# A change to a kernel

A Trainium2 kernel in raw Bass for eight cores. Each change is traced through the code before it is run; then its result is given, and at the end why.

## The inputs

From the reference program:

~~~python
kernel_name = 'mk_sandwich_d1_jaxref_1024_01be95'
def setup_inputs(seed: int = 0):
    np.random.seed(seed)
    _w = jnp.asarray
    def _L0_attn_setup():
        import jax, jax.numpy as jnp
        import numpy as np
        key = jax.random.key(seed)
        k1, k2, k3 = jax.random.split(key, 3)
        N, S, D = (8, 2048, 1024)
        x = jax.random.normal(k1, (N, S, D), dtype=jnp.float32)
        std = np.sqrt(2.0 / D).astype(np.float32)
        w_lhs = jax.random.normal(k2, (1, 1, D), dtype=jnp.float32) * std
        w_rhs = jax.random.normal(k3, (1, 1, D), dtype=jnp.float32) * std
        return {'x': x, 'w_lhs': w_lhs, 'w_rhs': w_rhs}
    _L0_attn_in = _L0_attn_setup()
    def _L0_ffn_setup():
        import jax, jax.numpy as jnp
        import numpy as np
        N_EXPERTS = 8
        TOP_K = 2
        D_MODEL = 1024
        HIDDEN = 4096
        ROUTED_H = 1024
        BATCH, SEQ = (2, 4096)
        key = jax.random.key(seed)
        ks = jax.random.split(key, 8)
        std = 0.02
        return {'x': jax.random.normal(ks[0], (BATCH, SEQ, D_MODEL), dtype=jnp.float32), 'w12': std * jax.random.normal(ks[1], (N_EXPERTS, 2 * ROUTED_H, D_MODEL), dtype=jnp.float32), 'w3': std * jax.random.normal(ks[2], (N_EXPERTS, D_MODEL, ROUTED_H), dtype=jnp.float32), 'shared_w1': std * jax.random.normal(ks[3], (HIDDEN, D_MODEL), dtype=jnp.float32), 'shared_w2': std * jax.random.normal(ks[4], (HIDDEN, D_MODEL), dtype=jnp.float32), 'shared_w3': std * jax.random.normal(ks[5], (D_MODEL, HIDDEN), dtype=jnp.float32), 'router_w': std * jax.random.normal(ks[6], (N_EXPERTS, D_MODEL), dtype=jnp.float32), 'expert_bias': jnp.zeros((N_EXPERTS,), dtype=jnp.float32)}
    _L0_ffn_in = _L0_ffn_setup()
    _d = {
        "L0_attn_x": _L0_attn_in["x"],
        "L0_attn_w_lhs": _L0_attn_in["w_lhs"],
        "L0_attn_w_rhs": _L0_attn_in["w_rhs"],
        "L0_ffn_w12": _L0_ffn_in["w12"],
        "L0_ffn_w3": _L0_ffn_in["w3"],
        "L0_ffn_shared_w1": _L0_ffn_in["shared_w1"],
        "L0_ffn_shared_w2": _L0_ffn_in["shared_w2"],
        "L0_ffn_shared_w3": _L0_ffn_in["shared_w3"],
        "L0_ffn_router_w": _L0_ffn_in["router_w"],
        "L0_ffn_expert_bias": _L0_ffn_in["expert_bias"],
    }
    _x0 = _d["L0_attn_x"]
    _d["L0_attn_x"] = jax.random.normal(jax.random.fold_in(jax.random.key(seed), 1), (8, 2048, 1024), dtype=_x0.dtype)
    del _x0
    return _d
~~~

## The kernel

This version passes the check below. Parts that the changes do not touch are left out, as marked.

~~~python
import numpy as np
import concourse.bass as bass
import concourse.mybir as mybir
from concourse.bass_utils import run_bass_kernel_spmd
F32 = mybir.dt.float32
BF16 = mybir.dt.bfloat16
I32 = mybir.dt.int32
U32 = mybir.dt.uint32
AX = mybir.AxisListType.X
ALU = mybir.AluOpType
ACT = mybir.ActivationFunctionType
P = 128
D = 1024
NCD = D // P
H_SH = 4096
NEXP = 8
RH = 1024
EPS = 1e-5
KB = 1024
NT = 16
T = NT * P
S_PIECES = [3, 3, 3, 3, 3, 3, 3, 3, 3, 3, 2]
UNITS = [[(u, u % 2)] for u in range(9)] + [[(9, 1), (10, 2)]]
NSU = len(UNITS)
assert sum(S_PIECES) * P == H_SH
DG = D + 2 * NEXP
NB = 16
XS_BLOCKS = NEXP * NB + 2
YS_BLOCKS = 40
NR = 4
NCST = 2 * NR * NEXP + NB + NEXP
def _act_table_idx(nc, set_name):
    from concourse.hw_specs import get_activation_tables
    for idx, name in enumerate(get_activation_tables(nc.m.arch).keys()):
        if name == set_name:
            return idx
    raise KeyError(set_name)
def build_program():
    QB = 512
    NQB = T // QB
    QT_PER_B = QB // P
    nc = bass.Bass("TRN2", target_bir_lowering=False, dynamic_dma_scratch_size=8 * KB)
    x_d = nc.dram_tensor("x", [T, D], F32, kind="ExternalInput").ap()
    wl_d = nc.dram_tensor("wl", [P, NCD], F32, kind="ExternalInput").ap()
    wr_d = nc.dram_tensor("wr", [P, NCD], F32, kind="ExternalInput").ap()
    ws_d = [nc.dram_tensor(f"ws{u}", [P, n * 3 * KB], F32, kind="ExternalInput").ap()
            for u, n in enumerate(S_PIECES)]
    we_d = nc.dram_tensor("we", [2 * NEXP, P, 12 * KB], F32, kind="ExternalInput").ap()
    rwt_d = nc.dram_tensor("rwt", [P, NCD * NEXP], F32, kind="ExternalInput").ap()
    cst_d = nc.dram_tensor("cst", [P, 3 * P + NCST], F32, kind="ExternalInput").ap()
    x2s_d = nc.dram_tensor("x2s", [T, D], F32, kind="Internal").ap()
    xs_d = nc.dram_tensor("xs", [XS_BLOCKS * P, DG // 2], I32, kind="Internal").ap()
    ys_d = nc.dram_tensor("ys", [YS_BLOCKS * P, D], F32, kind="Internal").ap()
    out_d = nc.dram_tensor("out", [T, D], F32, kind="ExternalOutput").ap()
    ARENA_B = 215 * KB
    _arena = nc.alloc_sbuf_tensor("arena0", [P, ARENA_B], mybir.dt.uint8)
    SB_BASE = nc.lookup_mloc(_arena).addr
    def sb_at(name, shape, dtype, off):
        fb = int(np.prod(shape[1:])) * mybir.dt.size(dtype)
        assert 0 <= off and off + fb <= ARENA_B, (name, off)
        return nc.alloc_sbuf_tensor_at(name, shape, dtype, offset=SB_BASE + off)
    a_fm = sb_at("afm", [P, NCD, T], BF16, 0)
    n1_fm = sb_at("n1fm", [P, NCD, T], BF16, 32 * KB)
    n1_tm = [sb_at(f"n1tm{i}", [P, D], BF16, (68 + 2 * i) * KB) for i in range(NT)]
    P_T = [sb_at(f"pt{b}", [P, NT, QB], BF16, (100 + 16 * b) * KB) for b in range(NQB)]
    x_off = [164, 168, 172, 192, 148, 152, 156, 160]
    x_r = [sb_at(f"xr{b}", [P, D], F32, o * KB) for b, o in enumerate(x_off)]
    sq = [sb_at(f"sq{b}", [P, NCD, P], BF16, (176 + 2 * b) * KB) for b in range(2)]
    lnb = [sb_at(f"lnb{b}", [1, 512], F32, o * KB) for b, o in enumerate((180, 182))]
    negb_row = sb_at("negb", [1, T], BF16, 184 * KB)
    zrow = sb_at("zrow", [P, DG // 2], I32, 188 * KB)
    n2_t = sb_at("n2fm", [P, NCD, T], BF16, 0)
    n2_fm = [n2_t[:, c, :] for c in range(NCD)]
    x2t = [sb_at(f"x2t{b}", [P, D], F32, (176 + 4 * b) * KB) for b in range(2)]
    n2_off = [50 * KB + 2 * DG * b for b in range(8)] + [184 * KB, 184 * KB + 2 * DG]
    n2tm = [sb_at(f"n2tm{b}", [P, DG], BF16, o) for b, o in enumerate(n2_off)]
    NB2 = len(n2tm)
    s_off = [32 * KB, 50 * KB, 104 * KB]
    e_off = [68 * KB, 92 * KB]
    s_all = {(sl, n): sb_at(f"sall_{sl}_{n}", [P, n * 3, KB], BF16, s_off[sl])
             for unit in UNITS for p, sl in unit for n in [S_PIECES[p]]}
    s_w12 = {k: v[:, 0:2 * k[1], :].rearrange("p (n k) (c q) -> p n k c q", k=2, q=P) for k, v in s_all.items()}
    s_w3 = {k: v[:, 2 * k[1]:3 * k[1], :] for k, v in s_all.items()}
    e_all = [sb_at(f"eall_{h}", [P, 12, KB], BF16, e_off[h]) for h in range(2)]
    e_w12 = [e_all[h][:, 0:8, :].rearrange("p (k c2) (c1 q) -> p k (c2 c1) q", k=2, q=512) for h in range(2)]
    e_w3 = [e_all[h][:, 8:12, :] for h in range(2)]
    acc = [sb_at(f"acc{i}", [P, D], F32, (116 + 4 * i) * KB) for i in range(NT)]
    ffn_off = [180 * KB]
    def sb_ffn(name, shape, dtype):
        o = ffn_off[0]
        ffn_off[0] += (int(np.prod(shape[1:])) * mybir.dt.size(dtype) + 63) // 64 * 64
        return sb_at(name, shape, dtype, o)
    xT = sb_ffn("xT", [P, NCD, P], BF16)
    xst = sb_ffn("xst", [P, DG], BF16)
    G = sb_ffn("G", [P, D], BF16)
    GT = sb_ffn("GT", [P, NCD, P], BF16)
    sg = [sb_ffn(f"sg{b}", [P, 512], F32) for b in range(2)]
    ysb = sb_ffn("ysb", [P, D], F32)
    SG_off = ffn_off[0]
    SG = [[sb_ffn(f"SG{b}_{j}", [P, 512], BF16) for j in range(5)] for b in range(2)]
    SG_end = ffn_off[0]
    rprod, rhot = (sb_at(n, [P, P], F32, (193 * KB + i * 512)) for i, n in enumerate(("rprod", "rhot")))
    NX2 = 5
    x2r = [sb_at(f"x2r{b}", [P, D], F32, (68 + 4 * b) * KB) for b in range(NX2)]
    osb = [sb_at(f"osb{b}", [P, D], F32, (88 + 4 * b) * KB) for b in range(4)]
    pp = SG_off
    def sb_seq(name, shape, dtype):
        nonlocal pp
        t = sb_at(name, shape, dtype, pp)
        fb = int(np.prod(shape[1:])) * mybir.dt.size(dtype)
        pp += (fb + 63) // 64 * 64
        return t
    wlv = sb_seq("wlv", [P, NCD], F32)
    wrv = sb_seq("wrv", [P, NCD], F32)
    wprod = sb_seq("wprod", [P, NCD], F32)
    tinyv = sb_seq("tinyv", [P, 1], F32)
    mv1 = sb_seq("mv1", [P, 2 * NT], F32)
    ve1, r1, nm1 = (sb_seq(n, [P, NT], F32) for n in ("ve1", "r1", "nm1"))
    assert pp <= SG_end
    pp = SG_end
    mhalf = sb_seq("mhalf", [P, 1], F32)
    onesb = sb_seq("onesb", [P, P], BF16)
    idnb = sb_seq("idnb", [P, P], BF16)
    ltri = sb_seq("ltri", [P, P], BF16)
    rwt_sb = sb_seq("rwt", [P, NCD, NEXP], BF16)
    RC = NR * NEXP
    csts = sb_seq("csts", [P, NCST], F32)
    biasr, iotaE, thr, base0 = (csts[:, 0:RC], csts[:, RC:2 * RC], csts[:, 2 * RC:2 * RC + NB],
                                csts[:, 2 * RC + NB:NCST])
    sc, vsc, mx8, ixf, E1, E2, tmp, prod = (
        sb_seq(n, [P, RC], F32) for n in ("sc", "vsc", "mx8", "ixf", "E1", "E2", "tmp", "prod"))
    ix8 = sb_seq("ix8", [P, RC], U32)
    M = sb_seq("M", [P, RC], BF16)
    base, cnt8, nb8, inc8, st8, one8, delta = (
        sb_seq(n, [P, NEXP], F32) for n in ("base", "cnt8", "nb8", "inc8", "st8", "one8", "delta"))
    slot = [sb_seq(f"slot{k}", [P, NT], F32) for k in range(2)]
    eF = [sb_seq(f"eF{k}", [P, NT], F32) for k in range(2)]
    ysl = [sb_seq(f"ysl{k}", [P, NT], F32) for k in range(2)]
    idy = [sb_seq(f"idy{k}", [P, NT], U32) for k in range(2)]
    idx = [sb_seq(f"idx{k}", [P, NT], U32) for k in range(2)]
    gate = sb_seq("gate", [P, NEXP], F32)
    one1 = sb_seq("one1", [P, 1], F32)
    gs_i = sb_seq("gs_i", [P, NEXP], I32)
    ge_i = sb_seq("ge_i", [P, NEXP], I32)
    gap_i = sb_seq("gap_i", [P, NEXP], I32)
    shift = sb_seq("shift", [P, NT], F32)
    mvy, mv2 = (sb_seq(n, [P, 2 * NT], F32) for n in ("mvy", "mv2"))
    vey, ry, d2y, ve2, r2, nm2, den = (
        sb_seq(n, [P, NT], F32) for n in ("vey", "ry", "d2y", "ve2", "r2", "nm2", "den"))
    bns = [sb_seq(f"bns{b}", [P, 12], F32) for b in range(2)]
    mv, vpe, rstd, nmr, bnst = mv2, ve2, r2, nm2, bns
    assert pp <= ARENA_B, f"persist overflow {pp}"
    class Ps:
        def __init__(self):
            self.gs = []
        def alloc(self, name, shape, dtype=F32):
            g = nc.psum_tensor(name, shape, dtype)
            h = g.__enter__()
            self.gs.append(g)
            return h
        def close(self):
            for g in reversed(self.gs):
                g.__exit__(None, None, None)
            self.gs = []
    phB = Ps()
# ... lines 166 to 180 left out
    phE = Ps()
    for i in range(6):
        phE.alloc(f"pad{i}", [P, 512], F32)
    tps = phE.alloc("tps", [P, NCD, P], BF16)
    xps = phE.alloc("xps", [P, NCD, P], BF16)
    phE.close()
    sem_guards = []
    def mksem(name):
        g = nc.semaphore(name)
        h = g.__enter__()
        sem_guards.append(g)
        return h
    names = ("s_c s_w s_cg s_z x20 x21 "
             "pe act dve pool ws0 ws1 ws2 we0 we1 "
             "ya0 ya1 ya2 ya3 yk0 yk1 yk2 yk3 xr0 xr1 xr2 xr3 xr4 xr5 xr6 xr7 os0 os1 os2 os3 "
             "cr_ha cr_hb cr_h1a cr_h2a cr_h1b cr_h2b cr_sa cr_sb cr_tp cr_gt cr_o cr_of "
             "cr_xp cr_xT cr_xl cr_xf cr_y cr_ys").split()
    names += [f"xl{i}" for i in range(8)]
    names += [f"sct{i}" for i in range(len(n2tm))]
    S = {n: mksem(n) for n in names}
    cnt = {n: 0 for n in names}
    _sem_name = {id(S[n]): n for n in names}
    def inc(s, n=1):
        cnt[_sem_name[id(s)]] += n
        return cnt[_sem_name[id(s)]]
    def cur(s):
        return cnt[_sem_name[id(s)]]
    ops = {"sync": [], "gpsimd": [], "tensor": [], "scalar": [], "vector": []}
    def E(eng, fn, drain=False):
        ops[eng].append((fn, drain))
    def W(eng, s, v):
        E(eng, lambda e, s=s, v=v: e.wait_ge(s, v))
    def dma(eng, out_ap, in_ap, s):
        v = inc(s, 16)
        E(eng, lambda e, o=out_ap, i=in_ap, ss=s: e.dma_start(out=o, in_=i).then_inc(ss, 16))
        return v
    x_tiled = x_d.rearrange("(n p) d -> n p d", p=P)
    x2s_tiled = x2s_d.rearrange("(n p) d -> n p d", p=P)
    xs_z = xs_d.rearrange("(n p) d -> p n d", p=P)
    ys_z = ys_d.rearrange("(n p) (a d) -> p n a d", p=P, d=512)
    out_tiled = out_d.rearrange("(n p) d -> n p d", p=P)
    TBL_LNEXP = _act_table_idx(nc, "natural_log_exp_and_others")
    TBL_SIG = _act_table_idx(nc, "sigmoid_and_others")
    TBL_SILU = _act_table_idx(nc, "silu_and_others")
    def load_table(idx):
        E("scalar", lambda e, idx=idx: e.add_instruction(
            mybir.InstLoadActFuncSet(name=nc.get_next_instruction_name(),
                                     act_func_set_id=idx, ins=[], outs=[])))
    load_table(TBL_LNEXP)
    waited = {}
    def wt(eng, tok):
        if tok is None:
            return
        if tok[0] == "dec":
            E(eng, lambda e: e.wait_ge(S[tok[1]], tok[2]).then_inc(S[tok[1]], -tok[2]))
        elif tok[0] == "peek":
            W(eng, S[tok[1]], tok[2])
        elif waited.get((eng, tok[0]), 0) < tok[1]:
            waited[(eng, tok[0])] = tok[1]
            W(eng, S[tok[0]], tok[1])
    def put(eng, fn, sem, drain=False):
        v = inc(S[sem])
        E(eng, lambda e: fn(e).then_inc(S[sem], 1), drain)
        return (sem, v)
    def give(eng, fn, sem):
        E(eng, lambda e: fn(e).then_inc(S[sem], 1))
    def credit(eng, sem, n=1):
        E(eng, lambda e: e.sem_inc(S[sem], n))
    def mm(out, lhsT, rhs, start, stop):
        return lambda e: e.matmul(out, lhsT, rhs, start=start, stop=stop, skip_group_check=True)
    def load(eng, out, in_, sem):
        return (sem, dma(eng, out, in_, S[sem]))
    def load_s_piece(p):
        n, sl = S_PIECES[p], slot_of[p]
        dma("gpsimd", s_all[sl, n][:, 0:2 * n, :],
            ws_d[p][:, 0:n * 2 * KB].rearrange("p (a b) -> p a b", b=KB), S[f"ws{sl}"])
        dma("gpsimd", s_all[sl, n][:, 2 * n:3 * n, :],
            ws_d[p][:, n * 2 * KB:n * 3 * KB].rearrange("p (a b) -> p a b", b=KB), S[f"ws{sl}"])
        s_loaded[p] = (f"ws{sl}", cur(S[f"ws{sl}"]))
    def load_e_half(k, h):
        for q in range(3):
            dma("gpsimd", e_all[h][:, 4 * q:4 * q + 4, :],
                we_d[2 * k + h, :, 4 * q * KB:(4 * q + 4) * KB].rearrange("p (a b) -> p a b", b=KB),
                S[f"we{h}"])
        e_loaded[(k, h)] = (f"we{h}", cur(S[f"we{h}"]))
    s_loaded, e_loaded = {}, {}
    slot_of = {p: sl for unit in UNITS for p, sl in unit}
    tiles_of = [[(p, sl, j) for p, sl in unit for j in range(S_PIECES[p])] for unit in UNITS]
    def V(fn, drain=True):
        E("vector", fn, drain)
    NXB = len(x_r)
    x_free, x_tok = {}, {}
    def x_load(n, buf):
        wt("sync", x_free.get(buf))
        x_tok[n] = load("sync", x_r[buf][:], x_tiled[n % NT], f"xl{buf}")
# ... lines 276 to 294 left out
    def moments(src, i, mv_):
        b = i % 2
        V(lambda e: e.bn_stats(bns[b][:, 0:6], src[:, 0:512]), False)
        V(lambda e: e.bn_stats(bns[b][:, 6:12], src[:, 512:1024]))
        V(lambda e: e.bn_aggr(mv_[:, 2 * i:2 * i + 2], bns[b][:]))
    def rsqrt(i, r_, ve_, tok):
        wt("gpsimd", tok)
        return put("gpsimd", lambda e: e.tensor_tensor(r_[:, i:i + 1], ve_[:, i:i + 1], mhalf[:], ALU.pow), "pool")
# ... lines 303 to 307 left out
    mm_s = [None]
    def tile(i):
        return slice(i * P, (i + 1) * P)
    def ln1_stats(i):
        wt("vector", x_tok[i])
        moments(x_r[i % NXB], i, mv1)
        t = put("vector", lambda e: e.tensor_scalar(
            ve1[:, i:i + 1], mv1[:, 2 * i + 1:2 * i + 2], float(EPS), None, ALU.add), "dve")
        r1_tok[i] = rsqrt(i, r1, ve1, t)
    def ln1_apply(i):
        wt("vector", r1_tok[i])
        t = put("vector", lambda e: e.tensor_scalar(
            nm1[:, i:i + 1], mv1[:, 2 * i:2 * i + 1], r1[:, i:i + 1], -1.0, ALU.mult, ALU.mult), "dve")
        wt("scalar", x_tok[i])
        wt("scalar", t)
        n1_tok[i] = x_free[i % NXB] = put("scalar", lambda e: e.activation(
            n1_tm[i][:], x_r[i % NXB][:], ACT.Identity, bias=nm1[:, i:i + 1], scale=r1[:, i:i + 1]), "act")
        if i + NXB < NT:
            x_load(i + NXB, i % NXB)
    def ln1_T(i):
        wt("tensor", n1_tok[i])
        wt("tensor", n1f_tok.get(i - 2))
        for c in range(NCD):
            f = lambda e, c=c: e.transpose(tp[i % 2][:, c, :], n1_tm[i][:, c * P:(c + 1) * P], idnb[:])
            if c == NCD - 1:
                tp_tok[i] = put("tensor", f, "pe")
            else:
                E("tensor", f)
    def ln1_fm(i):
        wt("scalar", tp_tok[i])
        n1f_tok[i] = put("scalar", lambda e: e.activation(n1_fm[:, :, tile(i)], tp[i % 2][:], ACT.Copy), "act")
    def ln1_a(i):
        if i == 0:
            wt("vector", w_tok)
            V(lambda e: e.tensor_mul(wprod[:], wlv[:], wrv[:]))
        wt("vector", n1f_tok[i])
        af_tok[i] = put("vector", lambda e: e.tensor_tensor(
            a_fm[:, :, tile(i)], n1_fm[:, :, tile(i)],
            wprod[:].rearrange("p (c o) -> p c o", o=1).to_broadcast([P, NCD, P]), ALU.mult), "dve")
        wt("gpsimd", af_tok[i])
        wt("gpsimd", brow_tok.get(i - 2))
        sq_tok[i] = put("gpsimd", lambda e: e.tensor_tensor(
            sq[i % 2][:], a_fm[:, :, tile(i)], a_fm[:, :, tile(i)], ALU.mult), "pool")
    def ln1_bound(i):
# ... lines 352 to 365 left out
        brow_free[blk] = put("scalar", lambda e: e.activation(
            row[:], brow[blk % 2][:], ACT.Ln, bias=tinyv[0:1, :]), "act", drain=True)
        t = put("scalar", lambda e: e.activation(row[:], row[:], ACT.Exp, scale=0.5), "act")
        wt("vector", t)
        negb_tok[blk] = lnb_free[blk] = put("vector", lambda e: e.tensor_scalar(
            negb_row[:, blk * QB:(blk + 1) * QB], row[:], -32.0, None, ALU.mult), "dve")
    def scores(b, it):
        k = ng[0] % 4
        ng[0] += 1
        q = slice(b * QB, (b + 1) * QB)
        wt("tensor", n1f_tok[QT_PER_B * b + QT_PER_B - 1])
        wt("tensor", af_tok[it])
        wt("tensor", stp_free.get(k))
        for c in range(NCD):
            E("tensor", mm(stp[k][:], a_fm[:, c, tile(it)], n1_fm[:, c, q], c == 0, False))
        wt("tensor", negb_tok[b])
        mm_s[0] = put("tensor", mm(stp[k][:], onesb[0:1, :], negb_row[:, q], False, True), "pe")
        to_exp.append((b, it, k, mm_s[0]))
    to_exp = []
    def exps():
        while to_exp:
            exp1(*to_exp.pop(0))
    def exp1(b, it, k, tok):
        wt("scalar", tok)
        exp_tok[b] = stp_free[k] = put("scalar", lambda e: e.activation(P_T[b][:, it, :], stp[k][:], ACT.Exp), "act")
    ready = []
    for s in range(NT + 3):
# ... lines 393 to 401 left out
            ln1_a(s - 2)
        i = s - 3
        if i >= 0:
            ln1_bound(i)
            ready += [(b, i) for b in range(NQB) if QT_PER_B * b + QT_PER_B - 1 < i]
            if i % QT_PER_B == QT_PER_B - 1:
                ready += [(i // QT_PER_B, it) for it in range(i + 1)]
        for _ in range(2):
            if ready:
                scores(*ready.pop(0))
        if s == NT - 1:
            wt("sync", z_tok)
            for z in range(XS_BLOCKS // 13):
                dma("sync", xs_z[:, z * 13:(z + 1) * 13, :],
                    zrow[:].rearrange("p (o d) -> p o d", o=1).to_broadcast([P, 13, DG // 2]), S["s_z"])
            for z in range(24, YS_BLOCKS):
                dma("sync", ys_z[:, z], zrow[:, 0:512].bitcast(F32).rearrange("p (a d) -> p a d", a=1).to_broadcast([P, 2, 512]),
                    S["s_z"])
    exps()
    for g in ready:
        scores(*g)
        exps()
    z_done = ("s_z", cur(S["s_z"]))
    av_tok, den_tok, y_free, ry_tok, r2_tok, x2_tok, n2a_tok, tp2_tok, n2_tok, logit_tok = (
        {}, {}, {}, {}, {}, {}, {}, {}, {}, {})
    def av(g):
        b, s = g // QT_PER_B, g % QT_PER_B
# ... lines 429 to 442 left out
    def y1(g):
        o = g % 2
        s = slice(g, g + 1)
        wt("vector", av_tok[g])
        V(lambda e: e.tensor_copy(den[:, s], denp[o][:]), False)
        moments(avp[o], g, mvy)
        V(lambda e: e.scalar_tensor_tensor(d2y[:, s], den[:, s], float(EPS), den[:, s], ALU.mult, ALU.mult))
        t = put("vector", lambda e: e.tensor_add(vey[:, s], d2y[:, s], mvy[:, 2 * g + 1:2 * g + 2]), "dve")
        ry_tok[g] = rsqrt(g, ry, vey, t)
    def y2(g):
# ... lines 453 to 458 left out
        y_free[g] = x_free[g % 4] = put("vector", lambda e: e.scalar_tensor_tensor(
            x2t[o][:], avp[o][:], ry[:, s], x_r[g % 4][:], ALU.mult, ALU.add), "dve")
        V(lambda e: e.tensor_scalar(
            shift[:, s], mvy[:, 2 * g:2 * g + 1], ry[:, s], -1.0, ALU.mult, ALU.mult))
        moments(x2t[o], g, mv2)
        t = put("vector", lambda e: e.tensor_scalar(
            ve2[:, s], mv2[:, 2 * g + 1:2 * g + 2], float(EPS), None, ALU.add), "dve")
        r2_tok[g] = rsqrt(g, r2, ve2, t)
        wt("sync", y_free[g])
# ... lines 468 to 470 left out
    def n2a(g):
        o = g % 2
        s = slice(g, g + 1)
        wt("vector", r2_tok[g])
        t = put("vector", lambda e: e.tensor_scalar(
            nm2[:, s], mv2[:, 2 * g:2 * g + 1], r2[:, s], -1.0, ALU.mult, ALU.mult), "dve")
        wt("scalar", t)
        buf = g % NB2
        wt("scalar", buf_free.get(buf))
        n2a_tok[g] = put("scalar", lambda e: e.activation(
            n2tm[buf][:, 0:D], x2t[o][:], ACT.Identity, bias=nm2[:, s], scale=r2[:, s]), "act")
    def n2t(g):
        wt("tensor", n2a_tok[g])
        wt("tensor", n2_tok.get(g - 1))
        for c in range(NCD):
            f = lambda e, c=c: e.transpose(tp2[:, c, :], n2tm[g % NB2][:, c * P:(c + 1) * P], idnb[:])
            if c == NCD - 1:
                tp2_tok[g] = put("tensor", f, "pe")
            else:
                E("tensor", f)
        wt("vector", tp2_tok[g])
        n2_tok[g] = put("vector", lambda e: e.tensor_copy(n2_t[:, :, tile(g)], tp2[:]), "dve")
    def logits(g):
        wt("tensor", n2_tok[g])
        wt("tensor", pos_free.get(g // NR - 1))
        for c in range(NCD):
            f = mm(logit[:, (g % NR) * NEXP:(g % NR + 1) * NEXP], n2_fm[c][:, tile(g)], rwt_sb[:, c, :], c == 0, c == NCD - 1)
            if c == NCD - 1:
                logit_tok[g] = put("tensor", f, "pe")
            else:
                E("tensor", f)
    pos_free, pos_tok, idx_tok, sct, buf_free, M_tok = {}, {}, {}, {}, {}, {}
    RPOS = 128
    def e3(t, n=NEXP):
        return t[:].rearrange("p (i e) -> p i e", e=n)
    def over(t, n):
        return t[:].rearrange("p (o e) -> p o e", o=1).to_broadcast([P, n, NEXP])
# ... lines 508 to 546 left out
    def route_b(q):
        cols = slice(NR * q, NR * q + NR)
        wt("vector", pos_tok[q])
        V(lambda e: e.tensor_tensor(
            e3(tmp), logit[:, RPOS:RPOS + RC].rearrange("p (i e) -> p i e", e=NEXP), over(base, NR), ALU.add))
        pos_free[q] = put("vector", lambda e: e.tensor_add(
            base[:], base[:], logit[:, RPOS + RC:RPOS + RC + NEXP]), "dve")
        for k, Ek in enumerate((E1, E2)):
            V(lambda e, Ek=Ek: e.tensor_mul(prod[:], Ek[:], tmp[:]))
            V(lambda e, k=k: e.reduce_sum(slot[k][:, cols], e3(prod), axis=AX))
            idx_tok[q] = put("vector", lambda e, k=k: e.tensor_copy(idx[k][:, cols], slot[k][:, cols]), "dve")
    def scatter(i):
        b = i % NB2
        wt("gpsimd", idx_tok[i // NR])
        wt("gpsimd", n2a_tok[i])
        wt("gpsimd", z_done)
        for k in range(2):
            v = inc(S[f"sct{b}"], 16)
            E("gpsimd", lambda e, k=k: e.indirect_dma_start(
                out=xs_d[:, :], out_offset=bass.IndirectOffsetOnAxis(ap=idx[k][:, i:i + 1], axis=0),
                in_=n2tm[b][:].bitcast(I32), in_offset=None).then_inc(S[f"sct{b}"], 16))
        sct[i] = buf_free[b] = (f"sct{b}", v)
    for g in range(4):
# ... lines 570 to 575 left out
    for g in range(NT):
        av(g)
        y1(g)
        if g >= 1:
            n2a(g - 1)
        if g >= 6 and (g - 6) % NR == 0:
            for i in range(g - 6, g - 6 + NR):
                logits(i)
        if g >= 2:
            n2t(g - 2)
        y2(g)
        q, s = divmod(g - 6, NR)
        if q >= 0 and s == 0:
            route_a(q)
# ... lines 590 to 593 left out
        if g >= 8:
            scatter(g - 8)
    load_table(TBL_SILU)
    def n2_turn(g):
        if g == NT - 2:
            n2a(NT - 1)
        n2t(g)
        if g == NT - 1:
            for i in range(NT - NR, NT):
                logits(i)
    wt("gpsimd", av_tok[NT - 1])
    load_e_half(0, 0)
    load_e_half(0, 1)
    BT, BX = 2, 3
    pair_free = [y_free[NT - 2], y_free[NT - 1]]
    bank_free = [None] * 4
    grp = [0]
    bank_i = [0]
    banks = [0, 1]
    SG_free = [None, None]
    nblk = [0]
    state = {}
    e_done = {}
    rel = []
    hooks = []
    post = {"u": None}
    def p1(u, tb, j, mid=None):
        pr = grp[0] % 2
        grp[0] += 1
# ... lines 623 to 631 left out
        for k in range(2):
# ... lines 633 to 638 left out
            if k == 0:
# ... lines 640 to 646 left out
                rel_act.clear()
                if mid is not None:
                    mid()
        wt("vector", ta)
        wt("vector", toks[1])
        wt("vector", SG_free[b])
        tv = put("vector", lambda e: e.tensor_mul(SG[b][j][:], sg[pr][:], hp[pr][1][:]), "dve")
        pair_free[pr] = tv
        last_p1[0] = toks[1]
# ... lines 656 to 659 left out
    add_tok = {}
    last_p1 = [None]
    def p2(u, tb, b, ready):
        tiles = tiles_of[u]
        wt("tensor", ready)
        for tt in range(4):
            ti = tb * 4 + tt
            for h in range(2):
# ... lines 668 to 686 left out
                if u == 0:
                    bank_free[k] = put("vector", lambda e, a=a, k=k: e.tensor_copy(a, ob[k][:]), "dve")
                else:
                    bank_free[k] = put("vector", lambda e, a=a, k=k: e.tensor_add(a, a, ob[k][:]), "dve")
                add_tok[(u, ti)] = bank_free[k]
            if u == NSU - 1 and tb < 3:
                hooks.append(lambda ti=ti: final_stats(ti))
            elif u == NSU - 1:
                final_stats(ti)
        SG_free[b] = t
        return t
    regs = {}
    for eng, et in (("tensor", nc.tensor), ("scalar", nc.scalar), ("vector", nc.vector), ("sync", nc.sync)):
        regs[eng] = [nc.alloc_register(et.engine, f"{n}_{eng}") for n in ("blo", "bhi")]
    def load_regs(eng, lo_ap, hi_ap):
        wt(eng, state["tab"])
        lo, hi = regs[eng]
        E(eng, lambda e: e.reg_load(lo, lo_ap))
        E(eng, lambda e: e.reg_load(hi, hi_ap))
    def loop(eng, body):
        keep = ops[eng]
        ops[eng] = inner = []
        reg = {}
        body(lambda: reg["i"])
        ops[eng] = keep
        lo, hi = regs[eng]
        def f(e):
            with e.If_lt(lo, hi):
                with e.Fori(lo, hi) as i:
                    i.min_val, i.max_val = 0, 38
                    reg["i"] = i
                    for fn, dr in inner:
                        fn(e)
                        if dr:
                            e.drain()
        E(eng, f)
    def e_h(half, which):
        for c in range(NCD):
            f = mm(hp[half][which][:], xT[:, c, :], e_w12[half][:, which, c, :], c == 0, c == NCD - 1)
            if c == NCD - 1:
                give("tensor", f, f"cr_h{which + 1}{'ab'[half]}")
            else:
                E("tensor", f)
    def e_T():
        wt("tensor", ("dec", "cr_hb", 1))
        for j in range(NCD):
            f = lambda e, j=j: e.transpose(tps[:, j, :], G[:, j * P:(j + 1) * P], idnb[:])
            if j == NCD - 1:
                give("tensor", f, "cr_tp")
            else:
                E("tensor", f)
    def e_X():
        wt("tensor", ("dec", "cr_xl", 16))
        for c in range(NCD):
            f = lambda e, c=c: e.transpose(xps[:, c, :], xst[:, c * P:(c + 1) * P], idnb[:])
            if c == NCD - 1:
                give("tensor", f, "cr_xp")
            else:
                E("tensor", f)
    def e_S2():
        wt("tensor", ("dec", "cr_gt", 1))
        wt("tensor", ("dec", "cr_of", 1))
        for h in range(2):
            for j in range(NCD):
                f = mm(ob[h][:], GT[:, j, :], e_w3[j // 4][:, j % 4, h * 512:(h + 1) * 512],
                       j == 0, j == NCD - 1)
                if j == NCD - 1:
                    give("tensor", f, "cr_o")
                else:
                    E("tensor", f)
    def act_h(half):
        wt("scalar", ("dec", f"cr_h1{'ab'[half]}", 1))
        give("scalar", lambda e: e.activation(sg[half][:], hp[half][0][:], ACT.Silu), f"cr_s{'ab'[half]}")
    def act_out():
        wt("scalar", ("dec", "cr_o", 1))
        wt("scalar", ("dec", "cr_ys", 16))
        give("scalar", lambda e: e.activation(ysb[:, 0:512], ob[0][:], ACT.Copy), "cr_y")
        wt("scalar", ("dec", "cr_o", 1))
        give("scalar", lambda e: e.activation(ysb[:, 512:1024], ob[1][:], ACT.Copy), "cr_y")
    def dve_h(half, k):
        ab = "ab"[half]
        wt("vector", ("dec", f"cr_s{ab}", 1))
        wt("vector", ("dec", f"cr_h2{ab}", 1))
        give("vector", lambda e: e.scalar_tensor_tensor(
            G[:, half * 512:(half + 1) * 512], sg[half][:], gate[:, k:k + 1], hp[half][1][:], ALU.mult, ALU.mult),
             f"cr_h{ab}")
    def dve_T():
        wt("vector", ("dec", "cr_tp", 1))
        give("vector", lambda e: e.tensor_copy(GT[:], tps[:]), "cr_gt")
    def dve_X():
        wt("vector", ("dec", "cr_xp", 1))
        V(lambda e: e.drain(), False)
        V(lambda e: e.tensor_copy(gate[:], xst[:, D:DG].bitcast(F32)))
        credit("vector", "cr_xf")
        give("vector", lambda e: e.tensor_copy(xT[:], xps[:]), "cr_xT")
    def expert(k, pending):
        for eng in ("tensor", "scalar", "vector"):
            load_regs(eng, gs_i[0:1, k:k + 1], ge_i[0:1, k:k + 1])
            E(eng, lambda e, eng=eng: e.reg_add(regs[eng][0], regs[eng][0], 1))
        wt("tensor", e_loaded[(k, 0)])
        wt("tensor", ("dec", "cr_xT", 1))
        wt("tensor", pair_free[0])
        e_h(0, 0)
        e_h(0, 1)
        act_h(0)
        dve_h(0, k)
        if pending is not None:
            pending()
        wt("tensor", e_loaded[(k, 1)])
        wt("tensor", pair_free[1])
        e_h(1, 0)
        e_h(1, 1)
        act_h(1)
        dve_h(1, k)
        wt("tensor", bank_free[BX])
        e_X()
        dve_X()
        for b in (BT, 0, 1):
            wt("tensor", bank_free[b])
        credit("tensor", "cr_of")
        def pe_turn(i):
            wt("tensor", ("dec", "cr_xT", 1))
            wt("tensor", ("dec", "cr_ha", 1))
            e_h(0, 0)
            e_T()
            e_h(0, 1)
            e_h(1, 0)
            e_h(1, 1)
            e_X()
            e_S2()
        def act_turn(i):
            act_h(0)
            act_h(1)
            act_out()
        def dve_turn(i):
            dve_T()
            dve_h(0, k)
            dve_h(1, k)
            dve_X()
        loop("tensor", pe_turn)
        loop("scalar", act_turn)
        loop("vector", dve_turn)
        pair_free[0], pair_free[1] = ("dec", "cr_ha", 1), None
        bank_free[0], bank_free[1] = ("dec", "cr_of", 1), None
        bank_free[BT], bank_free[BX] = None, ("peek", "cr_xT", 1)
        grp[0] = 0
        bank_i[0] = 0
    def expert_mid():
        e_T()
        dve_T()
    def expert_end(k):
        e_S2()
        act_out()
        rel.append(lambda t: e_done.__setitem__(k, t))
        rel_act.append(lambda t: e_done.__setitem__((k, "act"), t))
    def r_last():
        load_table(TBL_SIG)
        route_a(NT // NR - 1)
        load_table(TBL_SILU)
        credit("scalar", "cr_ys", 16)
    def r_blocks():
        bank_free[BT] = pos_free[NT // NR - 1]
        bank_free[BX] = n2_tok[NT - 1]
        V(lambda e: e.drain(), False)
        V(lambda e: e.tensor_sub(cnt8[:], base[:], base0))
        V(lambda e: e.tensor_tensor(
            rprod[:].rearrange("p (e k) -> p e k", k=NB),
            cnt8[:].rearrange("p (e o) -> p e o", o=1).to_broadcast([P, NEXP, NB]),
            thr.rearrange("p (o k) -> p o k", o=1).to_broadcast([P, NEXP, NB]), ALU.is_gt))
        V(lambda e: e.reduce_sum(nb8[:], rprod[:].rearrange("p (e k) -> p e k", k=NB), axis=AX))
        V(lambda e: e.tensor_scalar(nb8[:], nb8[:], 1.0, None, ALU.max), False)
        V(lambda e: e.memset(one8[:], 1.0))
        V(lambda e: e.tensor_tensor_scan(inc8[:], one8[:], nb8[:], 0.0, ALU.mult, ALU.add), False)
        V(lambda e: e.tensor_scalar(gap_i[:], nb8[:], -1.0, float(NB), ALU.mult, ALU.add))
        V(lambda e: e.tensor_sub(st8[:], inc8[:], nb8[:]), False)
        V(lambda e: e.tensor_copy(ge_i[:], inc8[:]))
        state["tab"] = put("vector", lambda e: e.tensor_copy(gs_i[:], st8[:]), "dve", drain=True)
    def r_out():
        V(lambda e: e.scalar_tensor_tensor(delta[:], st8[:], float(P), base0, ALU.mult, ALU.subtract))
        for k in range(2):
            V(lambda e, k=k: e.tensor_tensor(
                e3(rhot), iotaE[:, 0:NEXP].rearrange("p (o e) -> p o e", o=1).to_broadcast([P, NT, NEXP]),
                eF[k][:].rearrange("p (i o) -> p i o", o=1).to_broadcast([P, NT, NEXP]), ALU.is_equal))
            V(lambda e: e.tensor_tensor(e3(rprod), e3(rhot), over(delta, NT), ALU.mult))
            V(lambda e: e.reduce_sum(vpe[:], e3(rprod), axis=AX))
            V(lambda e, k=k: e.tensor_add(ysl[k][:], vpe[:], slot[k][:]))
        for k, op in enumerate((ALU.min, ALU.max)):
            state["idy"] = put("vector", lambda e, k=k, op=op: e.tensor_tensor(
                idy[k][:], ysl[0][:], ysl[1][:], op), "dve")
    def blocks_begin():
        for b in buf_free:
            wt("sync", buf_free[b])
        load_regs("sync", gs_i[0:1, 0:1], ge_i[0:1, NEXP - 1:NEXP])
        ends = [nc.alloc_register(nc.sync.engine, f"end{k}") for k in range(NEXP - 1)]
        gaps = [nc.alloc_register(nc.sync.engine, f"gap{k}") for k in range(NEXP - 1)]
        row, past = (nc.alloc_register(nc.sync.engine, n) for n in ("row", "past"))
        for k in range(NEXP - 1):
            E("sync", lambda e, k=k: e.reg_load(ends[k], ge_i[0:1, k:k + 1]))
            E("sync", lambda e, k=k: e.reg_load(gaps[k], gap_i[0:1, k:k + 1]))
        def place(e):
            e.reg_mov(row, ahead)
            for k in range(NEXP - 1):
                e.reg_alu(past, ahead, ends[k], op=ALU.is_ge)
                e.reg_alu(past, past, gaps[k], op=ALU.mult)
                e.reg_add(row, row, past)
        def rows(e):
            r = e.snap(row, min_val=0, max_val=XS_BLOCKS - 1)
            e.dma_start(out=xst[:].bitcast(I32), in_=xs_d[bass.ts(r, P), :]).then_inc(S["cr_xl"], 16)
        ahead = nc.alloc_register(nc.sync.engine, "ahead")
        E("sync", lambda e: e.dma_start(out=xst[:].bitcast(I32), in_=xs_d[0:P, :]).then_inc(S["cr_xl"], 16))
        E("sync", lambda e: e.reg_mov(ahead, 1))
        E("sync", place)
        wt("sync", ("dec", "cr_xf", 1))
        E("sync", rows)
        def sp_turn(i):
            E("sync", lambda e: e.reg_add(ahead, ahead, 1))
            E("sync", place)
            wt("sync", ("dec", "cr_xf", 1))
            E("sync", rows)
            wt("sync", ("dec", "cr_y", 2))
            credit("sync", "cr_of")
            E("sync", lambda e: e.dma_start(out=ys_d[bass.ts(i(), P), :], in_=ysb[:]).then_inc(S["cr_ys"], 16))
        loop("sync", sp_turn)
    def then(*fs):
        def f():
            for g, a in fs:
                g(*a)
        return f
    def s1_load():
        for b in buf_free:
            wt("gpsimd", buf_free[b])
        load_s_piece(1)
    def all_banks():
        banks[:] = [0, 1, 2, 3]
    hooks += [then((n2_turn, (NT - 2,)), (route_b, (2,)), (scatter, (8,))),
              then((n2_turn, (NT - 1,)), (scatter, (9,))),
              then((r_last, ()), (scatter, (10,))),
              then((ranks, (3,)), (scatter, (11,))),
              then((route_b, (3,)), (r_blocks, ()), (scatter, (12,)), (all_banks, ())),
              then((scatter, (13,)), (scatter, (14,)), (scatter, (15,)), (blocks_begin, ()), (s1_load, ())),
              r_out]
    ya_tok, yk_tok = {}, {}
    def gather(i, k):
        s = f"{'ya' if k == 0 else 'yk'}{i % 4}"
        v = inc(S[s], 16)
        E("gpsimd", lambda e: e.indirect_dma_start(
            out=acc[i][:], out_offset=None, in_=ys_d[:, :],
            in_offset=bass.IndirectOffsetOnAxis(ap=idy[k][:, i:i + 1], axis=0),
            compute_op=ALU.add).then_inc(S[s], 16))
        return (s, v)
    def gather_lower(i):
        if i == 0:
            wt("gpsimd", state["idy"])
            wt("gpsimd", state["ys"])
        wt("gpsimd", add_tok[(NEXP - 1, i)])
        wt("gpsimd", ya_tok.get(i - 4))
        ya_tok[i] = gather(i, 0)
    def gather_upper(i):
        if i == 0:
            wt("gpsimd", e_done[(NEXP - 1, "act")])
            wt("gpsimd", ("peek", "cr_ys", 16))
            wt("gpsimd", e_done[NEXP - 1])
        wt("gpsimd", add_tok[(NEXP, i)])
        wt("gpsimd", yk_tok.get(i - 4))
        yk_tok[i] = gather(i, 1)
    def final_stats(i):
        b = i % 2
        a = acc[i]
        V(lambda e: e.drain(), False)
        V(lambda e: e.bn_stats(bnst[b][:, 0:6], a[:, 0:512]), False)
        V(lambda e: e.bn_stats(bnst[b][:, 6:12], a[:, 512:1024]))
        V(lambda e: e.bn_aggr(mv[:, 2 * i:2 * i + 2], bnst[b][:]))
        t = put("vector", lambda e: e.tensor_scalar(
            vpe[:, i:i + 1], mv[:, 2 * i + 1:2 * i + 2], float(EPS), None, ALU.add), "dve")
        wt("gpsimd", t)
        state[("rstd", i)] = put("gpsimd", lambda e: e.tensor_tensor(
            rstd[:, i:i + 1], vpe[:, i:i + 1], mhalf[:], ALU.pow), "pool")
        if i > 0:
# ... lines 965 to 967 left out
    def x2_load(i):
        if i < NX2:
            wt("sync", e_done[NEXP - 1])
        wt("sync", state.get(("add", i - NX2)))
        state[("x2", i)] = load("sync", x2r[i % NX2][:], x2s_tiled[i, :, :], f"xr{i % NX2}")
    def final_out(i):
        b = i % 4
        wt("vector", state[("rstd", i)])
        V(lambda e: e.tensor_scalar(nmr[:, i:i + 1], mv[:, 2 * i:2 * i + 1], -1.0, None, ALU.mult))
        t = put("vector", lambda e: e.scalar_tensor_tensor(
            nmr[:, i:i + 1], nmr[:, i:i + 1], rstd[:, i:i + 1], shift[:, i:i + 1], ALU.mult, ALU.add), "dve")
        wt("scalar", t)
        wt("scalar", state.get(("out", i - 4)))
        t = put("scalar", lambda e: e.activation(osb[b][:], acc[i][:], ACT.Identity,
                                                 bias=nmr[:, i:i + 1], scale=rstd[:, i:i + 1]), "act")
        eng, sem = ("vector", "dve") if i == NT - 1 else ("gpsimd", "pool")
        wt(eng, t)
        wt(eng, state[("x2", i)])
        state[("add", i)] = put(eng, lambda e: e.tensor_tensor(
            osb[b][:], osb[b][:], x2r[i % NX2][:], ALU.add), sem)
# ... lines 988 to 1051 left out
    for i in range(NT - 4, NT):
        wt("sync", state[("out", i)])
    with nc.Block() as block:
        def emit(eng, name):
            for f, dr in ops[name]:
                f(eng)
                if dr:
                    eng.drain()
        @block.sync
        def _(eng):
            emit(eng, "sync")
        @block.gpsimd
        def _(eng):
            emit(eng, "gpsimd")
        @block.tensor
        def _(eng):
            emit(eng, "tensor")
        @block.scalar
        def _(eng):
            emit(eng, "scalar")
        @block.vector
        def _(eng):
            emit(eng, "vector")
    for g in reversed(sem_guards):
        g.__exit__(None, None, None)
    return nc
def _tiles(w12, w3, n):
    a = w12.reshape(2, n, P, NCD, P).transpose(4, 1, 0, 3, 2).reshape(P, n * 2 * D)
    b = w3.T.reshape(n, P, D).transpose(1, 0, 2).reshape(P, n * D)
    return np.ascontiguousarray(np.concatenate([a, b], axis=1))
def _prep_inputs(L0_attn_x, L0_attn_w_lhs, L0_attn_w_rhs, L0_ffn_w12, L0_ffn_w3,
                 L0_ffn_shared_w1, L0_ffn_shared_w2, L0_ffn_shared_w3,
                 L0_ffn_router_w, L0_ffn_expert_bias):
    f = lambda a: np.asarray(a, dtype=np.float32)
    x = f(L0_attn_x)
    w1, w2, w3s = f(L0_ffn_shared_w1), f(L0_ffn_shared_w2), f(L0_ffn_shared_w3)
# ... lines 1088 to 1090 left out
    for u, n in enumerate(S_PIECES):
        s = slice(h, h + n * P)
        shared[f"ws{u}"] = _tiles(np.stack([w1[s], w2[s]]), w3s[:, s], n)
        h += n * P
    we = np.empty((2 * NEXP, P, 12 * KB), np.float32)
    for e in range(NEXP):
        for hf in range(2):
            s = slice(hf * 512, (hf + 1) * 512)
            a = np.stack([w12[e, :RH][s], w12[e, RH:][s]]).reshape(2, 512, NCD, P).transpose(3, 0, 2, 1)
            b = w3[e][:, s].T.reshape(4, P, D).transpose(1, 0, 2)
            we[2 * e + hf, :, :8 * KB] = a.reshape(P, 8 * KB)
            we[2 * e + hf, :, 8 * KB:] = b.reshape(P, 4 * KB)
    rwt = np.ascontiguousarray(f(L0_ffn_router_w).reshape(NEXP, NCD, P).transpose(2, 1, 0).reshape(P, NCD * NEXP))
    wl = np.ascontiguousarray(f(L0_attn_w_lhs).reshape(NCD, P).T)
    wr = np.ascontiguousarray(f(L0_attn_w_rhs).reshape(NCD, P).T)
    bias = np.tile(f(L0_ffn_expert_bias).reshape(1, NEXP), (P, NR))
    ones = np.ones((P, P), np.float32)
    iota = np.tile(np.arange(NEXP, dtype=np.float32), (P, NR))
    thr = np.tile(np.arange(NB, dtype=np.float32) * P, (P, 1))
    base = np.tile(np.arange(NEXP, dtype=np.float32) * (NB * P), (P, 1))
    cst = np.ascontiguousarray(np.concatenate(
        [ones, np.eye(P, dtype=np.float32), np.triu(ones, 1), bias, iota, thr, base], axis=1))
    in_maps = []
    for i in range(x.shape[0]):
        in_maps.append({"x": np.ascontiguousarray(x[i]), "wl": wl, "wr": wr, "we": we,
                        "rwt": rwt, "cst": cst, **shared})
    return in_maps
def kernel(L0_attn_x, L0_attn_w_lhs, L0_attn_w_rhs, L0_ffn_w12, L0_ffn_w3,
           L0_ffn_shared_w1, L0_ffn_shared_w2, L0_ffn_shared_w3,
           L0_ffn_router_w, L0_ffn_expert_bias):
    in_maps = _prep_inputs(L0_attn_x, L0_attn_w_lhs, L0_attn_w_rhs, L0_ffn_w12,
                           L0_ffn_w3, L0_ffn_shared_w1, L0_ffn_shared_w2,
                           L0_ffn_shared_w3, L0_ffn_router_w, L0_ffn_expert_bias)
    nc = build_program()
    res = run_bass_kernel_spmd(nc, in_maps, core_ids=list(range(len(in_maps))))
    return np.stack([np.asarray(r["out"], dtype=np.float32) for r in res.results])
~~~

## The check

Each version is built for the chip and then run in the instruction-level simulator with its race detector on. The run must end, and the outputs must be finite and agree with the reference within bounds. A version can fail by a data race, a semaphore race, a deadlock, NaN or inf, wrong values, a read of memory that it has not written, or a refusal by the build. The simulator fills memory that was never written with NaN and refuses most reads of bytes that still belong to an earlier tile. The race detector takes semaphore waits and drains, with what follows from them, as order. Queue order serves between TensorE's matmuls and transposes, except in the row-tile case below; on another engine it does not order a compute instruction's write after an earlier compute instruction's read, whatever the distance. It also counts as data races, when nothing orders them, two engines on one PSUM bank and 32-partition quadrant, reads included; two matmuls from different row tiles of one tiling mode into one bank and quadrant; and two Pool instructions in which different Q7 cores both read or both write the same 16 partitions, the cores being counted from each operand's start partition. A wait on an engine's compute instruction covers its earlier compute instructions. Most reads of SBUF or PSUM bytes last written under another tensor's name are refused, padding included.

## Change 1, to the kernel above

~~~diff
--- before.py
+++ after.py
@@ -25,10 +25,11 @@
 assert sum(S_PIECES) * P == H_SH
 DG = D + 2 * NEXP
 NB = 16
-XS_BLOCKS = NEXP * NB + 2
+XS_STRIDE = NB + 1
+XS_BLOCKS = NEXP * XS_STRIDE + 2
 YS_BLOCKS = 40
 NR = 4
-NCST = 2 * NR * NEXP + NB + NEXP
+NCST = 2 * NR * NEXP + NB + 1 + NEXP
 def _act_table_idx(nc, set_name):
     from concourse.hw_specs import get_activation_tables
     for idx, name in enumerate(get_activation_tables(nc.m.arch).keys()):
@@ -100,6 +101,8 @@
     SG = [[sb_ffn(f"SG{b}_{j}", [P, 512], BF16) for j in range(5)] for b in range(2)]
     SG_end = ffn_off[0]
     rprod, rhot = (sb_at(n, [P, P], F32, (193 * KB + i * 512)) for i, n in enumerate(("rprod", "rhot")))
+    zrows = sb_at("zrows", [P, DG // 2], I32, 194 * KB)
+    assert 194 * KB + 2 * DG <= SG_off
     NX2 = 5
     x2r = [sb_at(f"x2r{b}", [P, D], F32, (68 + 4 * b) * KB) for b in range(NX2)]
     osb = [sb_at(f"osb{b}", [P, D], F32, (88 + 4 * b) * KB) for b in range(4)]
@@ -125,8 +128,8 @@
     rwt_sb = sb_seq("rwt", [P, NCD, NEXP], BF16)
     RC = NR * NEXP
     csts = sb_seq("csts", [P, NCST], F32)
-    biasr, iotaE, thr, base0 = (csts[:, 0:RC], csts[:, RC:2 * RC], csts[:, 2 * RC:2 * RC + NB],
-                                csts[:, 2 * RC + NB:NCST])
+    biasr, iotaE, thr, pidx, base0 = (csts[:, 0:RC], csts[:, RC:2 * RC], csts[:, 2 * RC:2 * RC + NB],
+                                      csts[:, 2 * RC + NB:2 * RC + NB + 1], csts[:, 2 * RC + NB + 1:NCST])
     sc, vsc, mx8, ixf, E1, E2, tmp, prod = (
         sb_seq(n, [P, RC], F32) for n in ("sc", "vsc", "mx8", "ixf", "E1", "E2", "tmp", "prod"))
     ix8 = sb_seq("ix8", [P, RC], U32)
@@ -140,9 +143,10 @@
     idx = [sb_seq(f"idx{k}", [P, NT], U32) for k in range(2)]
     gate = sb_seq("gate", [P, NEXP], F32)
     one1 = sb_seq("one1", [P, 1], F32)
-    gs_i = sb_seq("gs_i", [P, NEXP], I32)
     ge_i = sb_seq("ge_i", [P, NEXP], I32)
     gap_i = sb_seq("gap_i", [P, NEXP], I32)
+    more_i = sb_seq("more_i", [P, NEXP], I32)
+    idz = sb_seq("idz", [P, NEXP], U32)
     shift = sb_seq("shift", [P, NT], F32)
     mvy, mv2 = (sb_seq(n, [P, 2 * NT], F32) for n in ("mvy", "mv2"))
     vey, ry, d2y, ve2, r2, nm2, den = (
@@ -190,7 +194,7 @@
         h = g.__enter__()
         sem_guards.append(g)
         return h
-    names = ("s_c s_w s_cg s_z x20 x21 "
+    names = ("s_c s_w s_cg s_z s_zr x20 x21 "
              "pe act dve pool ws0 ws1 ws2 we0 we1 "
              "ya0 ya1 ya2 ya3 yk0 yk1 yk2 yk3 xr0 xr1 xr2 xr3 xr4 xr5 xr6 xr7 os0 os1 os2 os3 "
              "cr_ha cr_hb cr_h1a cr_h2a cr_h1b cr_h2b cr_sa cr_sb cr_tp cr_gt cr_o cr_of "
@@ -411,9 +415,8 @@
                 scores(*ready.pop(0))
         if s == NT - 1:
             wt("sync", z_tok)
-            for z in range(XS_BLOCKS // 13):
-                dma("sync", xs_z[:, z * 13:(z + 1) * 13, :],
-                    zrow[:].rearrange("p (o d) -> p o d", o=1).to_broadcast([P, 13, DG // 2]), S["s_z"])
+            for z in range(NEXP * XS_STRIDE, XS_BLOCKS):
+                dma("sync", xs_z[:, z], zrow[:], S["s_z"])
             for z in range(24, YS_BLOCKS):
                 dma("sync", ys_z[:, z], zrow[:, 0:512].bitcast(F32).rearrange("p (a d) -> p a d", a=1).to_broadcast([P, 2, 512]),
                     S["s_z"])
@@ -603,7 +606,6 @@
                 logits(i)
     wt("gpsimd", av_tok[NT - 1])
     load_e_half(0, 0)
-    load_e_half(0, 1)
     BT, BX = 2, 3
     pair_free = [y_free[NT - 2], y_free[NT - 1]]
     bank_free = [None] * 4
@@ -697,22 +699,20 @@
         return t
     regs = {}
     for eng, et in (("tensor", nc.tensor), ("scalar", nc.scalar), ("vector", nc.vector), ("sync", nc.sync)):
-        regs[eng] = [nc.alloc_register(et.engine, f"{n}_{eng}") for n in ("blo", "bhi")]
-    def load_regs(eng, lo_ap, hi_ap):
+        regs[eng] = nc.alloc_register(et.engine, f"turns_{eng}")
+    def load_regs(eng, turns):
         wt(eng, state["tab"])
-        lo, hi = regs[eng]
-        E(eng, lambda e: e.reg_load(lo, lo_ap))
-        E(eng, lambda e: e.reg_load(hi, hi_ap))
+        E(eng, lambda e: e.reg_load(regs[eng], turns))
     def loop(eng, body):
         keep = ops[eng]
         ops[eng] = inner = []
         reg = {}
         body(lambda: reg["i"])
         ops[eng] = keep
-        lo, hi = regs[eng]
+        n = regs[eng]
         def f(e):
-            with e.If_lt(lo, hi):
-                with e.Fori(lo, hi) as i:
+            with e.If_ne(n, 0):
+                with e.Fori(0, n) as i:
                     i.min_val, i.max_val = 0, 38
                     reg["i"] = i
                     for fn, dr in inner:
@@ -781,8 +781,7 @@
         give("vector", lambda e: e.tensor_copy(xT[:], xps[:]), "cr_xT")
     def expert(k, pending):
         for eng in ("tensor", "scalar", "vector"):
-            load_regs(eng, gs_i[0:1, k:k + 1], ge_i[0:1, k:k + 1])
-            E(eng, lambda e, eng=eng: e.reg_add(regs[eng][0], regs[eng][0], 1))
+            load_regs(eng, more_i[0:1, k:k + 1])
         wt("tensor", e_loaded[(k, 0)])
         wt("tensor", ("dec", "cr_xT", 1))
         wt("tensor", pair_free[0])
@@ -857,10 +856,13 @@
         V(lambda e: e.tensor_scalar(nb8[:], nb8[:], 1.0, None, ALU.max), False)
         V(lambda e: e.memset(one8[:], 1.0))
         V(lambda e: e.tensor_tensor_scan(inc8[:], one8[:], nb8[:], 0.0, ALU.mult, ALU.add), False)
-        V(lambda e: e.tensor_scalar(gap_i[:], nb8[:], -1.0, float(NB), ALU.mult, ALU.add))
+        V(lambda e: e.tensor_scalar(gap_i[:], nb8[:], -1.0, float(XS_STRIDE), ALU.mult, ALU.add))
+        V(lambda e: e.tensor_scalar(more_i[:], nb8[:], 1.0, None, ALU.subtract))
         V(lambda e: e.tensor_sub(st8[:], inc8[:], nb8[:]), False)
         V(lambda e: e.tensor_copy(ge_i[:], inc8[:]))
-        state["tab"] = put("vector", lambda e: e.tensor_copy(gs_i[:], st8[:]), "dve", drain=True)
+        V(lambda e: e.memset(zrows[:], 0))
+        state["tab"] = put("vector", lambda e: e.tensor_scalar(
+            idz[:], base[:], pidx, None, ALU.add), "dve", drain=True)
     def r_out():
         V(lambda e: e.scalar_tensor_tensor(delta[:], st8[:], float(P), base0, ALU.mult, ALU.subtract))
         for k in range(2):
@@ -876,7 +878,8 @@
     def blocks_begin():
         for b in buf_free:
             wt("sync", buf_free[b])
-        load_regs("sync", gs_i[0:1, 0:1], ge_i[0:1, NEXP - 1:NEXP])
+        wt("sync", state["zeros"])
+        load_regs("sync", ge_i[0:1, NEXP - 1:NEXP])
         ends = [nc.alloc_register(nc.sync.engine, f"end{k}") for k in range(NEXP - 1)]
         gaps = [nc.alloc_register(nc.sync.engine, f"gap{k}") for k in range(NEXP - 1)]
         row, past = (nc.alloc_register(nc.sync.engine, n) for n in ("row", "past"))
@@ -912,7 +915,16 @@
             for g, a in fs:
                 g(*a)
         return f
+    def zeros():
+        wt("gpsimd", state["tab"])
+        for k in range(NEXP):
+            v = inc(S["s_zr"], 16)
+            E("gpsimd", lambda e, k=k: e.indirect_dma_start(
+                out=xs_d[:, :], out_offset=bass.IndirectOffsetOnAxis(ap=idz[:, k:k + 1], axis=0),
+                in_=zrows[:], in_offset=None).then_inc(S["s_zr"], 16))
+        state["zeros"] = ("s_zr", v)
     def s1_load():
+        load_e_half(0, 1)
         for b in buf_free:
             wt("gpsimd", buf_free[b])
         load_s_piece(1)
@@ -923,7 +935,7 @@
               then((r_last, ()), (scatter, (10,))),
               then((ranks, (3,)), (scatter, (11,))),
               then((route_b, (3,)), (r_blocks, ()), (scatter, (12,)), (all_banks, ())),
-              then((scatter, (13,)), (scatter, (14,)), (scatter, (15,)), (blocks_begin, ()), (s1_load, ())),
+              then((scatter, (13,)), (scatter, (14,)), (scatter, (15,)), (zeros, ()), (blocks_begin, ()), (s1_load, ())),
               r_out]
     ya_tok, yk_tok = {}, {}
     def gather(i, k):
@@ -1107,9 +1119,10 @@
     ones = np.ones((P, P), np.float32)
     iota = np.tile(np.arange(NEXP, dtype=np.float32), (P, NR))
     thr = np.tile(np.arange(NB, dtype=np.float32) * P, (P, 1))
-    base = np.tile(np.arange(NEXP, dtype=np.float32) * (NB * P), (P, 1))
+    pidx = np.arange(P, dtype=np.float32).reshape(P, 1)
+    base = np.tile(np.arange(NEXP, dtype=np.float32) * (XS_STRIDE * P), (P, 1))
     cst = np.ascontiguousarray(np.concatenate(
-        [ones, np.eye(P, dtype=np.float32), np.triu(ones, 1), bias, iota, thr, base], axis=1))
+        [ones, np.eye(P, dtype=np.float32), np.triu(ones, 1), bias, iota, thr, pidx, base], axis=1))
     in_maps = []
     for i in range(x.shape[0]):
         in_maps.append({"x": np.ascontiguousarray(x[i]), "wl": wl, "wr": wr, "we": we,
~~~

### Trace

1. The hunks in order.
- Constants: `XS_STRIDE` = 17, `XS_BLOCKS` = 138 (was 130), `NCST` = 89.
- New tile `zrows` at 194 KB; `csts` gains a column `pidx`.
- `gs_i` goes; `more_i` and `idz` come; new semaphore `s_zr`.
- Sync zero fill of `xs_d` shrinks from all blocks to `range(NEXP * XS_STRIDE, XS_BLOCKS)`.
- `load_e_half(0, 1)` moves from after the attention loop into `s1_load`.
- One register per engine; loops become `If_ne(n, 0)` and `Fori(0, n)`.
- `expert` loads `more_i`; `r_blocks` computes `gap_i` with 17, `more_i`, `zrows`, `idz`.
- `blocks_begin` waits `state["zeros"]` and loads `ge_i[7]`; `zeros()` scatters eight sets of zero rows; host `base` and `pidx` change.

2. Constants. The columns are 32 + 32 + 16 + 1 + 8 = 89, equal to `NCST`, and the host concatenates bias, iota, thr, pidx, base in that order. The slices 0:32, 32:64, 64:80, 80:81, 81:89 agree. How `csts` is loaded is left out.

3. `zrows` space. The ffn tiles start at 184320 B: xT 2048, xst 2112, G 2048, GT 2048, sg 4096, ysb 4096, so `SG_off` = 200768. `zrows` covers 198656 to 200736, so the assertion holds. It lies in `ysb` (196672 to 200768) and in `x_r[3]` (196608 to 200704); `rprod` and `rhot` end exactly at 198656. Persistent growth is tens of bytes.

4. Does anything else still use those bytes? The last printed reader of `x_r[3]` is `y2(15)` on vector, followed by drains before the memset. `ysb` is written by `act_out`, which needs `cr_o`; that follows from PE work on a transposed block, which follows `cr_xl` from sync, which follows `wt("sync", state["zeros"])` at 128 on `s_zr`. The zero scatters have finished reading by then. Closed by that wait.

5. Vector neighbours in `r_blocks`. `gap_i` reads `nb8`, drained after the memset of `one8`. `more_i` = nb - 1 is drained. `ge_i` reads `inc8`, written before two drains. `idz` reads `base` and the `[P, 1]` fp32 scalar `pidx`, and is drained; its `put` is `state["tab"]`, so `more_i`, `ge_i`, `gap_i`, `zrows` and `idz` are complete when tab is met. Operands are legal for VectorE in SBUF.

6. Does the zero scatter cover the tails and spare live rows? After `route_b(3)`, `base[e]` = 2176·e + cnt_e. `idz[p, e]` = 2176·e + cnt_e + p. With cnt = 500, rows 500 to 627 of that expert are cleared, and nb = 4 reads rows 0 to 511. With cnt = 0, nb = 1 and rows 0 to 127 are cleared. With cnt = 2048, rows 2048 to 2175 are cleared, the end of the stride. All rows read as real blocks are written; zero rows and token rows are disjoint. Sync waits for every `buf_free` and for `s_zr` before its first load, so these real reads follow the writes.

7. Loop counts. The sync register holds ge_i[7] = B, the total number of blocks; `Fori(0, n)` gives i = 0 to B - 1, the same as before since st8[0] = 0. An expert runs its straight-line block plus nb - 1 turns; with nb = 1 the `If_ne` skips. That equals the old range lo + 1 to hi. Register comparison and loop calls stand in roles like the earlier ones.

8. The moved half load. `e_loaded[(0, 1)]` is filled when the hook with `s1_load` is traced. Its destination 92 KB to 116 KB lost its attention users by the earlier `wt("gpsimd", av_tok[NT - 1])`, still on the same queue. `expert(0)`'s place in the trace is left out.

9. Which blocks does sync load? It loads block 0, sets `ahead` to 1 and loads `rows`; then each of B turns does `reg_add(ahead, ahead, 1)`, `place`, `rows`. The loads are thus ahead = 0, 1, 2, ..., B + 1: two past the last real block. For ahead = B, every `ends[k]` with k = 0 to 6 is at most B, so row = B + 7·17 - inc8[6] = 119 + nb_7. For ahead = B + 1 it is 120 + nb_7.

10. Who writes blocks 119 + nb_7 and 120 + nb_7? In the old code the zero fill had 130 // 13 = 10 DMAs of 13 blocks, all 130, so 112 + nb_7 and 113 + nb_7 were zero for any count. Now the sync fill writes only z = 136 and 137. Of those only 136 is reached, by 120 + nb_7 with nb_7 = 16, when expert 7 has more than 1920 of 2048 tokens.

11. Real numbers. There are 4096 assignments over 8 experts, about 512 each. Take cnt_7 = 500, nb_7 = 4: the extra loads are blocks 123 and 124. Block 123 is rows 512 to 639 of expert 7; zero rows reach only 627. Block 124 is rows 640 to 767, and nobody writes it. With cnt_7 = 512 exactly, block 123 is covered, yet block 124 is still unwritten. In general the zero rows end at cnt_7 + 127, below (nb_7 + 1)·128, so block 120 + nb_7 is outside them for every count; with nb_7 < 16 nothing writes it.

12. Is the extra load really executed and used? Each `rows` waits one `cr_xf`: 1 + B in all. `dve_X` credits one per `e_X`; the printed experts give B of them (one in the straight line plus nb - 1 turns each), so one more precedes expert 0 in left-out code. The loads up to ahead = B + 1 therefore issue. Block index B is also transposed by the last `e_X`, and `dve_X` copies its `gate` columns and `xT`, so unwritten rows of block 119 + nb_7 reach PE and VectorE. The output never uses them, because no expert follows; yet the read itself happens.

13. Could another fault come first? The eight zero scatters follow the token scatters on one queue with only the wait for `state["tab"]` between, but they name distinct rows. The Trainium skill, on DMA, says nothing orders two DMAs without the completion semaphore; distinct rows need no order, and the reader waits for all of them. No deadlock appears: zeros waits on vector's tab, which precedes it and does not wait on gpsimd's later work.

14. Weighing. The layout, zero scatter, aliasing and turn counts hold. The prefetch beyond the final block now reads DRAM rows of `xs_d` that were never written, for any ordinary token count on any schedule. The forecast is a read of unwritten memory at the last turns of the sync loop. Should the DMA carry the fill through as integers, the same bytes would show as NaN, which is the second possibility.

Verdict before the run: it reads memory that it has not written, or goes out of bounds (chance of passing: 9 in 100).

### Result

The version read memory that it had not written, or went out of bounds.

~~~text
RuntimeError: Attempt to read data for DRAM tensor xs accessed memory that's partially uninitialized
~~~

## Trying a fix

Steps 9 to 11 found this fault. The message's tensor `xs` is `xs_d`, which `rows` loads for `ahead` = B and B + 1: blocks 119 + nb_7 and 120 + nb_7. The shortened fill `range(NEXP * XS_STRIDE, XS_BLOCKS)` omits them; the static fill must cover 120 to 137.

~~~diff
--- before.py
+++ after.py
@@ -416,5 +416,5 @@
         if s == NT - 1:
             wt("sync", z_tok)
-            for z in range(NEXP * XS_STRIDE, XS_BLOCKS):
+            for z in range((NEXP - 1) * XS_STRIDE + 1, XS_BLOCKS):
                 dma("sync", xs_z[:, z], zrow[:], S["s_z"])
             for z in range(24, YS_BLOCKS):
~~~

With nb_7 from 1 to 16, the extra loads lie in blocks 120 to 136 and 121 to 137, all now filled. Token scatters wait for `z_done`, and the zero scatters follow that wait, so neither is overwritten late. The fill uses 18 DMAs instead of two, against 130 blocks originally, and `z_done` takes the larger count. A fault in the new tail or loop path could still be hidden, though the trace supports both. Chance of passing: 87 in 100.

The patched version passed the check.

The run confirms that filling blocks 120 to 137 cures the read; not run on a chip. It gives back 16 blocks of the narrowed fill. "omits them" is too broad: with nb_7 = 16, block 120 + nb_7 is 136, already filled. Nor "must" the static fill cover them: bounding the row in `place` would serve. The ranges given before the run are one block too long: with nb_7 from 1 to 16, 119 + nb_7 runs from 120 to 135 and 120 + nb_7 from 121 to 136, so block 137 is filled but never loaded. That `z_done` orders the fill against the scatters is supported by the pass, not tested alone.

## Why change 1 failed

A DRAM row may be loaded only once something has written it, even if no output uses the load. Before the change, ten DMAs of 13 blocks zeroed all 130, so the run-on past expert 7 always met zeros.

On a chip the stale rows would reach `xT` and `gate`, but the printed turns store no output from them: the checker objects, and likely nothing else (not run).

The trace in hindsight. Steps 9 to 11 decided it. Recounted, those hold, as do `NCST` 89, `SG_off` 200768 and the 4096 assignments.

Step 12 goes too far where it concludes that unwritten rows reach PE and VectorE: block B is transposed, but its "unwritten rows of block 119 + nb_7" do not exist when cnt_7 is a nonzero multiple of 128, as step 11's own 512 case shows. Its extra `cr_xf` credit rested on left-out code. Step 3 is loose where it puts `zrows` in `x_r[3]`: by its own numbers `zrows` ends at 200736, 32 bytes past the end of `x_r[3]`, and only `ysb` holds it whole. That does not touch the verdict. The first result confirms the read; the message does not name the load. Step 13's finding of no other fault is supported by the pass of the patched version, whose one changed line leaves the zero scatters and the new loops as they were.

To carry over. When a full zero fill of a DRAM scratch is narrowed to the rows in use, count the prefetches past the last block and check that each block they land on still has a writer.
